# A change to a kernel

A Trainium2 kernel in Tile for eight cores. Each change is traced through the code before it is run; then its result is given, and at the end why.

## The inputs

From the reference program:

~~~python
kernel_name = 'mk_seq_preln_d1_jaxref_r8_710799'
~~~

The reference program's inputs, by name, type and shape, before any split over the cores:

~~~text
L0_attn_hidden_states: bfloat16 [8, 256, 128]
L0_attn_Wq: bfloat16 [128, 128]
L0_attn_Wk: bfloat16 [128, 128]
L0_attn_Wv: bfloat16 [128, 128]
L0_attn_Wb: bfloat16 [4, 128]
L0_attn_qconv_w: bfloat16 [128, 4]
L0_attn_kconv_w: bfloat16 [128, 4]
L0_attn_vconv_w: bfloat16 [128, 4]
L0_attn_fir_short_w: bfloat16 [4, 32, 3]
L0_attn_fir_long_w: bfloat16 [4, 32, 63]
L0_attn_gate_w1: bfloat16 [256, 160]
L0_attn_gate_b1: bfloat16 [256]
L0_attn_gate_w2: bfloat16 [16, 256]
L0_attn_log_temp: bfloat16 [4]
L0_attn_base_bias: bfloat16 [4, 4]
L0_attn_floor_raw: bfloat16 [4, 4]
L0_attn_onorm_w: bfloat16 [32]
L0_attn_Wo: bfloat16 [128, 128]
L0_ffn_Wg: bfloat16 [128, 8]
L0_ffn_W11: bfloat16 [8, 128, 256]
L0_ffn_W12: bfloat16 [8, 128, 256]
L0_ffn_W2: bfloat16 [8, 256, 128]
~~~

## The kernel

This version passes the check below.

~~~python
import numpy as np
import ml_dtypes
import concourse.bass as bass
import concourse.tile as tile
from concourse import mybir
from concourse.libnrt import PhysicalAddress, get_dma_mask_from_physical, logical_to_physical_core_id
BF = mybir.dt.bfloat16
F32 = mybir.dt.float32
ALU = mybir.AluOpType
AF = mybir.ActivationFunctionType
AX = mybir.AxisListType
EPS_LN = 1e-5
def input_shard_spec():
    return {"L0_attn_hidden_states": (("core_a", "core_b", "hbm"), None, None)}
def _consts():
    p = np.arange(128)[:, None]
    f = np.arange(128)[None, :]
    same = (p // 32) == (f // 32)
    cols = {}
    parts = []
    off = 0
    def add(name, a):
        nonlocal off
        full = np.zeros((128, a.shape[1]), np.float32)
        full[: a.shape[0]] = a
        cols[name] = (off, a.shape[0], a.shape[1])
        parts.append(full)
        off += a.shape[1]
    hs = ((p // 32) == np.arange(4)[None, :]).astype(np.float32)
    i32 = np.arange(32)[None, :]
    add("ident", (p == f).astype(np.float32))
    add("hsel", hs)
    add("negL", -(i32 < (p % 32)).astype(np.float32))
    add("r32", (i32 == (p % 32)).astype(np.float32))
    add("bd", same.astype(np.float32))
    add("maskP", ((p % 32) <= i32).astype(np.float32))
    add("negI", -(p == f).astype(np.float32))
    add("cent", (p == f) - same / 32.0)
    add("hsel32", hs / 32.0)
    add("cen128", (p == f) - np.full((128, 128), 1 / 128.0))
    add("avg", np.full((128, 128), 1 / 128.0))
    for pi in (3, 1, 0):
        for s in range(2):
            m = np.zeros((128, 32), np.float32)
            for h in range(4):
                m[h * 32:(h + 1) * 32, 8 * pi + 2 * h + s] = 1 / 32.0
            add(f"sel{pi}{s}", m)
    add("rep32", (np.arange(32)[:, None] == (f % 32)).astype(np.float32))
    add("ones", np.ones((1, 128), np.float32))
    return np.concatenate(parts, 1), cols
WARM = 6
def kernel(tc, ins, outs):
    nc = tc.nc
    g = {k.replace("L0_attn_", "a_").replace("L0_ffn_", "f_"): v[tuple(slice(None) for _ in v.shape)] for k, v in ins.items()}
    carr, ccols = _consts()
    ctab = nc.inline_tensor(carr.astype(ml_dtypes.bfloat16), name="ctab")
    CW = carr.shape[1]
    CA = 196
    V, S, P, T = nc.vector, nc.scalar, nc.gpsimd, nc.tensor
    LNEXP = "natural_log_exp_and_others"
    with tc.sbuf_pool(name="sb", bufs=1) as sb:
        ob = sb.tile([128, 2, 128], BF, name="ob")
        every = sb.tile([128, 7, 256], BF, name="every")
        with tc.manual_schedule():
            _body(tc, nc, g, ctab, ccols, CW, CA, V, S, P, T, LNEXP, sb, ob)
        _gather_to_rank0(tc, nc, ob, every, outs[0])
def _gather_to_rank0(tc, nc, ob, every, out):
    with tc.collective(replica_groups=[list(range(8))], shared_outs=[every[:]], sems=3) as cc:
        recv = cc.sems
        group = (0, 0, 0, 0, 1, 1, 2, 2)
        for arm in tc.SwitchCoreId([mybir.EngineType.Pool, mybir.EngineType.SP]):
            node, rank = arm.node_id_4, arm.logical % 8
            phys = [logical_to_physical_core_id(arm.logical - rank + r, node) for r in range(8)]
            mask = [get_dma_mask_from_physical(p, phys[0]) for p in phys]
            if rank:
                pa = PhysicalAddress.from_phys(phys[0], node_id=node)
                cc.remote_dma(every[:, rank - 1, :], ob[:].rearrange("p t d -> p (t d)"), remote_sem=recv[group[rank]], pid=pa.pnc, routing_id=pa.rid, dma_engine_mask=mask[rank])
            else:
                cc.wait_entry_barrier(synchronizes=[every[:]])
                nc.sync.dma_start(out=out[0].rearrange("(p t) d -> p (t d)", t=2), in_=ob[:].rearrange("p t d -> p (t d)"))
                for k, rs in enumerate(((1, 2, 3), (4, 5), (6, 7))):
                    lo, hi = rs[0], rs[-1] + 1
                    cc.wait_inc(recv[k], sum(mask[r].bit_count() for r in rs), acquire=[every[:, lo - 1:hi - 1]])
                    nc.sync.dma_start(out=out[lo:hi].rearrange("r (p t) d -> p r (t d)", t=2), in_=every[:, lo - 1:hi - 1])
def _body(tc, nc, g, ctab, ccols, CW, CA, V, S, P, T, LNEXP, sb, ob):
    with tc.psum_pool(name="ps", bufs=1) as pp:
        def ps(shape, dt=F32):
            return pp.tile(shape, dt, name="ps", tag="ps", bufs=8)
        late = _attn(tc, nc, g, ctab, ccols, CW, CA, V, S, P, T, LNEXP, sb, ps)
        _tail(tc, nc, g, ctab, ccols, CW, CA, V, S, P, T, LNEXP, sb, ps, ob, late)
def _attn(tc, nc, g, ctab, ccols, CW, CA, V, S, P, T, LNEXP, sb, ps):
    def st(shape, dt, name, **k):
        return sb.tile(shape, dt, name=name, **k)
    def mm(out, lhsT, rhs, start=True, stop=True):
        T.matmul(out, lhsT, rhs, start=start, stop=stop, skip_group_check=True)
    xt = st([128, 2, 128], BF, "xt")
    ct = st([128, CW], BF, "ct")
    W3 = st([128, 3, 128], BF, "W3")
    cw = st([128, 3, 4], BF, "cw")
    wb = st([4, 128], BF, "wb")
    fw = st([128, 68], BF, "fw")
    P.memset(fw[:, 0:65:64], 0.0)
    gw1 = st([128, 2, 160], BF, "gw1")
    gw2 = st([16, 256], BF, "gw2")
    b1b = st([128, 2], BF, "b1b")
    row = st([1, 36], BF, "row")
    selp = st([128, 6, 128], BF, "selp")
    P.memset(selp[:, :, 32:128], 0.0)
    onw = st([32, 1], BF, "onw")
    wo = st([128, 128], BF, "wo")
    xp = st([128, 2, 128], BF, "xp")
    wg = st([128, 8], BF, "wg")
    w11 = st([128, 8, 256], BF, "w11")
    w12 = st([128, 8, 256], BF, "w12")
    w2 = st([128, 8, 2, 128], BF, "w2")
    S.dma_start(cw[:, 0, :], g["a_kconv_w"][:, :])
    S.dma_start(row[:, 0:4], g["a_log_temp"].unsqueeze(0))
    D = nc.sync.dma_start
    D(xt[:], g["a_hidden_states"][0].rearrange("(t p) d -> p t d", p=128))
    D(W3[:, 0, :], g["a_Wk"][:, :])
    D(ct[:, 0:CA], ctab[:, 0:CA])
    D(cw[:, 1, :], g["a_vconv_w"][:, :])
    D(W3[:, 1, :], g["a_Wv"][:, :])
    D(wb[:], g["a_Wb"][:, :])
    D(cw[:, 2, :], g["a_qconv_w"][:, :])
    D(W3[:, 2, :], g["a_Wq"][:, :])
    D(fw[:, 1:64], g["a_fir_long_w"].rearrange("h d k -> (h d) k"))
    D(fw[:, 65:68], g["a_fir_short_w"].rearrange("h d k -> (h d) k"))
    D(ct[:, CA:CW], ctab[:, CA:CW])
    so = ccols["sel30"][0]
    D(selp[:, :, 0:32], ctab[:, so:so + 192].rearrange("p (a b) -> p a b", a=6))
    D(row[:, 4:20], g["a_floor_raw"].rearrange("h p -> (h p)").unsqueeze(0))
    D(row[:, 20:36], g["a_base_bias"].rearrange("h p -> (h p)").unsqueeze(0))
    D(gw1[:], g["a_gate_w1"].rearrange("(a p) c -> p a c", p=128))
    D(gw2[:], g["a_gate_w2"][:, :])
    D(b1b[:], g["a_gate_b1"].rearrange("(a p) -> p a", p=128))
    D(onw[:], g["a_onorm_w"].unsqueeze(1))
    D(wo[:], g["a_Wo"][:, :])
    D(xp[:], g["a_hidden_states"][0].rearrange("(p t) d -> p t d", t=2))
    D(wg[:], g["f_Wg"][:, :])
    D(w11[:], g["f_W11"].rearrange("e h i -> h e i"))
    D(w12[:], g["f_W12"].rearrange("e h i -> h e i"))
    D(w2[:], g["f_W2"].rearrange("e (a p) h -> p e a h", p=128))
    def C(name):
        o, rows, w = ccols[name]
        return ct[0:rows, o:o + w]
    ident = C("ident")
    warm = st([128, 512], BF, "warm")
    V.memset(warm[:], 0.0)
    one1 = st([1, 128], F32, "one1")
    P.memset(one1[:], 1.0)
    epsc = st([128, 2], F32, "epsc")
    P.memset(epsc[:, 0:1], EPS_LN)
    P.memset(epsc[:, 1:2], 1e-6)
    xnT = st([128, 3 + 256], BF, "xnT")
    PB = st([128, 4, 318], BF, "PB")
    vpad = PB[:, 3, :]
    vT = PB[:, 3, 62:318]
    P.memset(xnT[:, 0:3], 0.0)
    P.memset(PB[:, 3, 0:62], 0.0)
    km = st([128, 8, 128], BF, "km")
    PTx = st([128, 4, 2, 128], BF, "PTx")
    V.memset(km[:], 0.0)
    V.memset(PTx[:], 0.0)
    S.preload_act_table_set(LNEXP)
    wps = ps([128, 512])
    for i in range(WARM):
        mm(wps[:], warm[:, 0:128], warm[:])
    bs = st([128, 2, 6], F32, "bs")
    mv = st([128, 2, 2], F32, "mv")
    rs = st([128, 2], F32, "rs")
    for t in range(2):
        V.bn_stats(bs[:, t, :], xt[:, t, :])
    for t in range(2):
        V.bn_aggr(mv[:, t, :], bs[:, t, :])
    gr = st([1, 20], F32, "gr")
    ga = st([1, 20], F32, "ga")
    S.activation(rs[:], mv[:, :, 1], AF.Ln, bias=epsc[:, 0:1])
    V.scalar_tensor_tensor(ga[:, 0:4], row[:, 0:4], -1.0, row[:, 0:4], ALU.mult, ALU.max)
    S.activation(rs[:], rs[:], AF.Exp, scale=-0.5)
    S.activation(ga[:, 0:4], ga[:, 0:4], AF.Exp, scale=-1.0)
    xn = st([128, 2, 128], BF, "xn")
    for t in range(2):
        V.tensor_scalar(xn[:, t, :], xt[:, t, :], mv[:, t, 0:1], rs[:, t:t + 1], ALU.subtract, ALU.mult)
    dgs, wps3 = [], []
    def wtap_mm(j):
        wp = ps([128, 4, 128])
        mm(wp[:], W3[:, j, :], dgs[j][:])
        wps3.append(wp)
    def diag(j):
        dg = st([128, 4, 128], BF, f"dg{j}")
        P.affine_select(dg[:], cw[:, j, :].unsqueeze(2).to_broadcast([128, 4, 128]),
                        [[0, 4], [1, 128]], ALU.is_equal, 0.0, base=0, channel_multiplier=-1)
        dgs.append(dg)
    M17 = st([128, 32, 17], BF, "M17")
    diag(0)
    diag(1)
    P.tensor_copy(M17[:], C("r32").unsqueeze(2).to_broadcast([128, 32, 17]))
    diag(2)
    w1s = st([128, 256], BF, "w1s")
    P.memset(w1s[:], 0.0)
    nh = st([128, 8], F32, "nh")
    P.memset(nh[:], -0.5)
    Vs = st([128, 4, 316], BF, "Vs")
    P.memset(Vs[:, :, 0:60], 0.0)
    FW = st([128, 4, 17], BF, "FW")
    Wd = st([128, 4, 32, 17], BF, "Wd")
    wt = [st([128, 4, 128], BF, f"wt{j}") for j in range(3)]
    def warmers(n, N=512):
        wps = ps([128, 512])
        for _ in range(n):
            mm(wps[:, 0:N], warm[:, 0:128], warm[:, 0:N])
    wtap_mm(0)
    warmers(1)
    S.copy(wt[0][:], wps3[0][:])
    S.activation(ga[:, 0:4], ga[:, 0:4], AF.Ln, bias=1.0)
    S.preload_act_table_set("silu_and_others")
    tp = ps([128, 2, 128], BF)
    for t in range(2):
        T.transpose(tp[:, t, :], xn[:, t, :], ident)
    V.tensor_copy(xnT[:, 3:259], tp[:].rearrange("p t d -> p (t d)"))
    wbp = ps([128, 4], BF)
    wbT = st([128, 4], BF, "wbT")
    T.transpose(wbp[:], wb[:], ident[0:4, 0:4])
    wtap_mm(1)
    V.tensor_copy(wt[1][:], wps3[1][:])
    flp = []
    def fwt():
        FWp = ps([128, 4, 17])
        for s in range(4):
            for h in range(4):
                mm(FWp[32 * s:32 * s + 32, h, :], ident[:, 32 * h:32 * h + 32], fw[:, s:s + 65:4], start=(h == 0))
        S.copy(FW[:], FWp[:])
    def fwd(h, E):
        E.tensor_tensor(Wd[:, h], FW[:, h, :].unsqueeze(1).to_broadcast([128, 32, 17]), M17[:], ALU.mult)
    def vsh(x):
        vp = ps([128, 2, 256])
        for hh in range(2):
            h = 2 * x + hh
            for s in range(4):
                mm(vp[32 * s:32 * s + 32, hh, :], ident[:, 32 * h:32 * h + 32], vpad[:, 59 + s:315 + s], start=(hh == 0))
        S.copy(Vs[:, 2 * x:2 * x + 2, 60:316], vp[:])
    firq = list(range(17))
    def fill(n):
        if not flp:
            flp.append(ps([128, 2, 256]))
        fl = flp[0]
        for _ in range(n):
            if not firq:
                return
            m = firq.pop(0)
            for h in range(4):
                hs = slice(32 * h, 32 * h + 32)
                if m < 16:
                    mm(fl[hs, 1, :], Wd[:, h, :, m], Vs[:, h, 4 * m:4 * m + 256], start=(m == 0))
                else:
                    mm(fl[hs, 0, :], Wd[:, h, :, m], Vs[:, h, 60:316], start=False)
    kT = st([128, 256], BF, "kT")
    qT = st([128, 256], BF, "qT")
    cps = []
    def conv(j):
        cp = ps([128, 256])
        for t in range(4):
            mm(cp[:], wt[j][:, t, :], xnT[:, t:t + 256], start=(t == 0), stop=(t == 3))
        cps.append(cp)
    conv(0)
    S.activation(kT[:], cps[0][:], AF.Silu)
    V.tensor_copy(wbT[:], wbp[:])
    small = ps([128, 2, 2, 4])
    wtap_mm(2)
    fwt()
    fwd(0, P)
    for t in range(2):
        mm(small[:, 0, t, :], xnT[:, 3 + 128 * t:131 + 128 * t], wbT[:])
    conv(1)
    beta = st([128, 8], F32, "beta")
    S.activation(beta[:], small[:, 0].rearrange("p a b -> p (a b)"), AF.Tanh, scale=0.5)
    S.copy(wt[2][:], wps3[2][:])
    S.activation(vT, cps[1][:], AF.Silu)
    k2 = st([128, 256], BF, "k2")
    V.tensor_mul(k2[:], kT[:], kT[:])
    def gram(rhs):
        G = [ps([128, 2, 32]) for _ in range(4)]
        for t in range(2):
            for c in range(4):
                for h in range(4):
                    hs, cs = slice(32 * h, 32 * h + 32), slice(128 * t + 32 * c, 128 * t + 32 * c + 32)
                    mm(G[h][32 * c:32 * c + 32, t, :], kT[hs, cs], rhs[hs, cs])
        return G
    GQ = gram(kT)
    for t in range(2):
        mm(small[:, 1, t, :], k2[:, 128 * t:128 * t + 128], C("hsel"))
    ktp = ps([128, 2, 128], BF)
    for t in range(2):
        T.transpose(ktp[:, t, :], kT[:, 128 * t:128 * t + 128], ident)
    conv(2)
    S.activation(qT[:], cps[2][:], AF.Silu)
    S.activation(gr[:, 4:20], row[:, 4:20], AF.Tanh, scale=0.5)
    vtp = ps([128, 2, 128], BF)
    for t in range(2):
        T.transpose(vtp[:, t, :], vT[:, 128 * t:128 * t + 128], ident)
    V.tensor_scalar(beta[:], beta[:], 1.0, 0.5, ALU.add, ALU.mult)
    A1 = st([128, 4, 2, 32], F32, "A1")
    nL = C("negL").unsqueeze(1).to_broadcast([128, 2, 32])
    for h in range(4):
        V.tensor_tensor(A1[:, h], GQ[h][:], nL, ALU.mult)
    ske = st([128, 8], F32, "ske")
    V.tensor_scalar(ske[:], small[:, 1].rearrange("p a b -> p (a b)"), 1e-6, None, ALU.add)
    rk = st([128, 8], F32, "rk")
    P.tensor_tensor(rk[:], ske[:], nh[:], ALU.pow)
    P.tensor_scalar(gr[:, 4:20], gr[:, 4:20], 1.0, 0.025, ALU.add, ALU.mult)
    fwd(2, P)
    fwd(3, P)
    W = _gate_weights(tc, C, S, V, P, T, mm, ps, st, ident, gw1, gw2, b1b, row, onw, wo, xt, one1, gr, w1s)
    dd = st([128, 8], F32, "dd")
    V.reciprocal(dd[:], ske[:])
    V.tensor_mul(dd[:], dd[:], beta[:])
    X = st([128, 4, 2, 96], BF, "X", tag="X", bufs=2)
    AT = st([128, 4, 2, 32], BF, "AT", tag="AT", bufs=2)
    ddb = dd[:].rearrange("p (t h) -> p h t", t=2).unsqueeze(3).to_broadcast([128, 4, 2, 32])
    rkb = rk[:].rearrange("p (t h) -> p h t", t=2).unsqueeze(3).to_broadcast([128, 4, 2, 32])
    V.tensor_tensor(X[:, :, :, 0:32], A1[:], ddb, ALU.mult)
    V.transpose(AT[:], X[:, :, :, 0:32])
    V.tensor_tensor(X[:, :, :, 64:96], ktp[:].rearrange("p t (h d) -> p h t d", h=4), ddb, ALU.mult)
    V.tensor_mul(rk[:], rk[:], beta[:])
    V.tensor_tensor(X[:, :, :, 32:64], vtp[:].rearrange("p t (h d) -> p h t d", h=4), rkb, ALU.mult)
    kt = st([128, 2, 128], BF, "kt")
    V.tensor_copy(kt[:], ktp[:])
    q2 = st([128, 256], BF, "q2")
    V.tensor_mul(q2[:], qT[:], qT[:])
    fwd(1, V)
    V.scalar_tensor_tensor(gr[:, 0:4], row[:, 0:4], 0.0, ga[:, 0:4], ALU.max, ALU.add)
    V.tensor_scalar(gr[:, 0:4], gr[:, 0:4], 1e-4, None, ALU.add)
    V.reciprocal(gr[:, 0:4], gr[:, 0:4])
    vsh(0)
    vsh(1)
    warmers(1)
    PQ = gram(qT)
    warmers(1)
    PT = st([128, 4, 2, 32], BF, "PT")
    for h in range(4):
        S.copy(PT[:, h], PQ[h][:])
    P.tensor_tensor(PT[:].rearrange("p h t d -> p (h t) d"), PT[:].rearrange("p h t d -> p (h t) d"),
                    C("maskP").unsqueeze(1).to_broadcast([128, 8, 32]), ALU.mult)
    for c in range(4):
        q = slice(32 * c, 32 * c + 32)
        P.tensor_copy(PTx[q, :, :, q], PT[q])
    W["mm"](0)
    warmers(2)
    rq = st([128, 256], F32, "rq")
    sqe = st([128, 8], F32, "sqe")
    rqh = st([128, 2, 8], BF, "rqh")
    P4 = st([128, 2, 128, 4], BF, "P4")
    prods = st([128, 4, 4, 256], BF, "prods")
    paths = [PB[:, i, 62:318] for i in range(4)]
    P.tensor_mul(prods[:, 3, 3, :], paths[3], paths[3])
    mps = []
    for it in range(5):
        lo = 0 if it < 4 else 32
        SQ = []
        for x in range(2):
            sqt = ps([128, 2, 2, 96])
            hs = slice(2 * x, 2 * x + 2)
            for c in range(4):
                q = slice(32 * c, 32 * c + 32)
                mm(sqt[q, :, :, 32:96], ident[q, q], X[q, hs, :, 32:96], start=True, stop=False)
            for hh in range(2):
                for t in range(2):
                    for c in range(4):
                        q = slice(32 * c, 32 * c + 32)
                        mm(sqt[q, hh, t, lo:96], AT[q, 2 * x + hh, t, :], X[q, 2 * x + hh, t, lo:96], start=False)
            SQ.append(sqt)
            if x == 0 and it in (1, 2, 4):
                fill(3)
            elif x == 0 and it == 3:
                for i in range(2):
                    mps.append(ps([128, 4, 128]))
                    mm(mps[i][:], ident, C("negI").unsqueeze(1).to_broadcast([128, 4, 128]), start=True, stop=False)
        Xn = st([128, 4, 2, 96], BF, "X", tag="X", bufs=2)
        if it < 4:
            ATn = st([128, 4, 2, 32], BF, "AT", tag="AT", bufs=2)
            S.copy(Xn[:, 0:2, :, 0:32], SQ[0][:, :, :, 0:32])
            S.copy(Xn[:, 0:2, :, 32:96], SQ[0][:, :, :, 32:96])
            V.transpose(ATn[:, 0:2], Xn[:, 0:2, :, 0:32])
            V.tensor_copy(Xn[:, 2:4, :, 0:32], SQ[1][:, :, :, 0:32])
            V.transpose(ATn[:, 2:4], Xn[:, 2:4, :, 0:32])
            W["ev"](it)
            S.copy(Xn[:, 2:4, :, 32:96], SQ[1][:, :, :, 32:96])
            q = slice(32 * it, 32 * it + 32)
            V.tensor_copy(km[q, it:8:4, :], kt[q, :, :])
            AT = ATn
        else:
            V.tensor_copy(Xn[:, 0:2, :, 32:96], SQ[0][:, :, :, 32:96])
            S.copy(Xn[:, 2:4, :, 32:96], SQ[1][:, :, :, 32:96])
            fill(5)
            S.copy(P4[:, :, :, 3], vtp[:])
        X = Xn
        if it == 0:
            sq = ps([128, 2, 4])
            for t in range(2):
                mm(sq[:, t, :], q2[:, 128 * t:128 * t + 128], C("hsel"))
            V.tensor_scalar(sqe[:], sq[:].rearrange("p a b -> p (a b)"), 1e-6, None, ALU.add)
            P.tensor_tensor(sqe[:], sqe[:], nh[:], ALU.pow)
            P.tensor_copy(rqh[:, 0, :], sqe[:])
            P.tensor_tensor(rqh[:, 1, :], sqe[:], rqh[:, 0, :], ALU.subtract)
            W["norms"]()
        elif it < 3:
            W["mm"](it)
    MT = st([128, 8, 128], BF, "MT")
    Bp = ps([128, 8, 32])
    def U(h, t):
        return X[:, h, t, 32:64]
    def Wk(h, t):
        return X[:, h, t, 64:96]
    def bmm(c):
        for h in range(4):
            mm(Bp[32 * h:32 * h + 32, c, :], km[:, c, 32 * h:32 * h + 32], U(h, c // 4), start=(c == 0), stop=False)
    bmm(0)
    for t in range(2):
        for h in range(4):
            mm(mps[t][32 * h:32 * h + 32, :, 32 * h:32 * h + 32], Wk(h, t), km[:, 4 * t:4 * t + 4, 32 * h:32 * h + 32], start=False, stop=True)
        for c in range(max(1, 4 * t), min(4 * t + 4, 7)):
            bmm(c)
    fill(3)
    rqp = ps([128, 256])
    Sc = st([128, 8, 32], BF, "Sc")
    V.tensor_copy(Sc[:, 1, :], Bp[:, 0, :])
    S.mul(MT[:, 1, :], mps[0][:, 1, :], -1.0)
    S.mul(MT[:, 2:4, :], mps[0][:, 2:4, :], -1.0)
    S.mul(MT[:, 4:7, :], mps[1][:, 0:3, :], -1.0)
    SBD = st([128, 8, 128], BF, "SBD")
    Qn = st([128, 256], BF, "Qn")
    def sbd(c):
        V.tensor_tensor(SBD[:, c, :].rearrange("p (h d) -> p h d", h=4), Sc[:, c, :].unsqueeze(1).to_broadcast([128, 4, 32]),
                        C("bd").rearrange("p (h d) -> p h d", h=4), ALU.mult)
    def intra(O, part):
        for t in range(2):
            for h in range(4):
                mm(O[32 * h:32 * h + 32, 128 * t:128 * t + 128], (U, Wk)[part](h, t), PTx[:, h, t, :], start=(t == 0), stop=False)
    def squared(src):
        cpx = ps([128, 256])
        mm(cpx[:], C("cent"), src)
        s2 = st([128, 256], BF, "s2", tag="s2", bufs=4)
        S.activation(s2[:], cpx[:], AF.Square)
        return s2
    def p4(i):
        pt_ = ps([128, 2, 128], BF)
        for t in range(2):
            T.transpose(pt_[:, t, :], paths[i][:, 128 * t:128 * t + 128], ident)
        return pt_
    def step(c):
        mm(Bp[:, c, :], MT[:, c, :], Sc[:, c, :], start=False, stop=True)
    def evac(c):
        V.tensor_copy(Sc[:, c + 1, :], Bp[:, c, :])
        if c < 6:
            sbd(c + 1)
    step(1)
    sbd(1)
    for t in range(2):
        for a in range(2):
            for h in range(4):
                mm(rqp[32 * h:32 * h + 32, 128 * t:128 * t + 128], rqh[:, a, 4 * t + h:4 * t + h + 1].to_broadcast([128, 32]), ident, start=(t == 0 and a == 0))
    S.copy(rq[:], rqp[:])
    S.preload_act_table_set("gelu_and_others")
    evac(1)
    step(2)
    Qp = ps([128, 256])
    intra(Qp, 1)
    fill(2)
    evac(2)
    step(3)
    fill(17)
    S.copy(PB[:, 0:2, 62:318], flp[0][:])
    evac(3)
    V.tensor_tensor(Qn[:], qT[:], Qp[:], ALU.subtract)
    step(4)
    op = ps([128, 256])
    intra(op, 0)
    s2s = {3: squared(paths[3])}
    evac(4)
    step(5)
    s2s[1] = squared(paths[1])
    s2s[0] = squared(paths[0])
    hps = [ps([128, 256]) for _ in range(2)]
    for a in range(2):
        mm(hps[a][:], W["w1x"][:, 128 * a:128 * a + 128], xnT[:, 3:259], start=True, stop=False)
    evac(5)
    step(6)
    for c in range(1, 7):
        mm(op[:, 32 * c:32 * c + 32], SBD[:, c, :], Qn[:, 32 * c:32 * c + 32], start=False)
    stp = ps([128, 256])
    for n, pi in enumerate((3, 1, 0)):
        mm(stp[:], selp[:, 2 * n, :], paths[pi], start=(n == 0), stop=False)
    evac(6)
    for h in range(4):
        hs = slice(32 * h, 32 * h + 32)
        mm(op[hs, 224:256], Sc[hs, 7, :], Qn[hs, 224:256], start=False)
    dT = paths[2]
    V.tensor_tensor(dT, op[:], rq[:], ALU.mult)
    for n, pi in enumerate((3, 1, 0)):
        mm(stp[:], selp[:, 2 * n + 1, :], s2s[pi][:], start=False, stop=(n == 2))
    s2d = squared(dT)
    stt = st([128, 256], BF, "stt")
    V.tensor_copy(stt[:], stp[:])
    for a in range(2):
        cs = slice(128 * a, 128 * a + 128)
        mm(hps[a][:], W["w1d"][:, 0, cs], dT, start=False, stop=False)
        mm(hps[a][:], W["w1s"][:, cs], stt[:], start=False, stop=False)
    return dict(locals())
def _tail(tc, nc, g, ctab, ccols, CW, CA, V, S, P, T, LNEXP, sb, ps, ob, L):
    st, mm, C, ident, W, paths, PB, dT, squared, s2d, P4, xp, epsc, wg, w11, w12, w2, p4, warm, prods, hps, vtp = (
        L[k] for k in "st mm C ident W paths PB dT squared s2d P4 xp epsc wg w11 w12 w2 p4 warm prods hps vtp".split())
    def warmers(n, N=512):
        wps = ps([128, 512])
        for _ in range(n):
            mm(wps[:, 0:N], warm[:, 0:128], warm[:, 0:N])
    hmT = st([128, 2, 256], BF, "hmT")
    p40 = p4(0)
    p41 = p4(1)
    S.copy(P4[:, :, :, 0], p40[:])
    lgp = ps([128, 2, 16])
    for t in range(2):
        mm(lgp[:, t, :], C("ones"), W["brow"][:], start=(t == 0), stop=False)
    for a in range(2):
        cs = slice(128 * a, 128 * a + 128)
        mm(hps[a][:], W["w1d"][:, 1, cs], s2d[:], start=False, stop=True)
        S.activation(hmT[:, a, :], hps[a][:], AF.Gelu, bias=W["b1"][:, a:a + 1])
    S.preload_act_table_set(LNEXP)
    p42 = p4(2)
    Gp = ps([128, 2, 4, 4, 4])
    def gmm(i, j):
        for t in range(2):
            for a, b in ({(i, j), (j, i)}):
                mm(Gp[:, t, a, b, :], prods[:, i, j, 128 * t:128 * t + 128], C("hsel32"))
    for i, j in ((0, 0), (0, 3)):
        P.tensor_mul(prods[:, i, j, :], paths[i], paths[j])
    P.tensor_mul(prods[:, 1, 3, :], paths[1], paths[3])
    V.tensor_tensor(prods[:, 2, :, :], PB[:, :, 62:318], dT.unsqueeze(1).to_broadcast([128, 4, 256]), ALU.mult)
    V.tensor_tensor(prods[:, 1, 0:2, :], PB[:, 0:2, 62:318], paths[1].unsqueeze(1).to_broadcast([128, 2, 256]), ALU.mult)
    V.tensor_copy(P4[:, :, :, 2], p42[:])
    V.tensor_copy(P4[:, :, :, 1], p41[:])
    for i, j in ((3, 3), (0, 0), (0, 3), (2, 0), (2, 1), (2, 2), (2, 3)):
        gmm(i, j)
    for t in range(2):
        for a in range(2):
            mm(lgp[:, t, :], hmT[:, a, 128 * t:128 * t + 128], W["w2T"][:, a, :], start=False, stop=(a == 1))
    for i, j in ((1, 0), (1, 1), (1, 3)):
        gmm(i, j)
    warmers(10)
    lgv = lgp[:].rearrange("p t (h k) -> p (t h) k", h=4)
    mx = st([128, 8], F32, "mx")
    V.tensor_reduce(mx[:], lgv, AX.X, ALU.max)
    lg = st([128, 8, 4], F32, "lg")
    V.tensor_tensor(lg[:], lgv, mx[:].unsqueeze(2).to_broadcast([128, 8, 4]), ALU.subtract)
    ex = st([128, 8, 4], F32, "ex")
    S.activation(ex[:], lg[:], AF.Exp)
    Gs_ = st([128, 2, 4, 4, 4], F32, "Gsb")
    V.tensor_scalar(Gs_[:], Gp[:], 1e-5, None, ALU.add)
    se = st([128, 8], F32, "se")
    V.reduce_sum(se[:], ex[:], axis=AX.X)
    fl = st([128, 8, 4], F32, "fl")
    V.tensor_tensor(fl[:], W["floor"].rearrange("p (h k) -> p h k", h=4).unsqueeze(1).to_broadcast([128, 2, 4, 4]),
                    se[:].unsqueeze(2).to_broadcast([128, 8, 4]), ALU.mult)
    w4 = st([128, 8, 4], F32, "w4")
    V.tensor_max(w4[:], ex[:], fl[:])
    ww = st([128, 8, 4, 4], F32, "ww")
    V.tensor_tensor(ww[:], w4[:].unsqueeze(2).to_broadcast([128, 8, 4, 4]), w4[:].unsqueeze(3).to_broadcast([128, 8, 4, 4]), ALU.mult)
    wwv = ww[:].rearrange("p (t h) i j -> p t (i j) h", t=2)
    wg_ = st([128, 8, 16], F32, "wgr")
    V.tensor_tensor(wg_[:].rearrange("p (t h) k -> p t k h", t=2), wwv, Gs_[:].rearrange("p t i j h -> p t (i j) h"), ALU.mult)
    ms = st([128, 8], F32, "ms")
    V.reduce_sum(ms[:], wg_[:], axis=AX.X)
    S.activation(ms[:], ms[:], AF.Ln)
    S.activation(ms[:], ms[:], AF.Exp, scale=-0.5)
    w4n = st([128, 8, 4], BF, "w4n")
    V.tensor_tensor(w4n[:], w4[:], ms[:].unsqueeze(2).to_broadcast([128, 8, 4]), ALU.mult)
    pr = st([128, 2, 128, 4], BF, "pr")
    ytp = [ps([128, 128]) for _ in range(2)]
    yacc = [ps([128, 128]) for _ in range(2)]
    xcp = [ps([128, 256]) for _ in range(2)]
    for x in xcp:
        mm(x[:], C("cen128"), W["xT"][:], start=True, stop=False)
    for t in range(2):
        mm(yacc[t][:], ident, xp[:, t, :], start=True, stop=False)
    ynT = st([128, 256], BF, "ynT")
    for t in range(2):
        V.tensor_tensor(pr[:, t].rearrange("p (h d) k -> p h d k", h=4), P4[:, t].rearrange("p (h d) k -> p h d k", h=4),
                        w4n[:, 4 * t:4 * t + 4, :].unsqueeze(2).to_broadcast([128, 4, 32, 4]), ALU.mult)
        for i in range(4):
            mm(ytp[t][:], pr[:, t, :, i], ident, start=(i == 0), stop=(i == 3))
        (S.copy if t == 0 else V.tensor_copy)(ynT[:, 128 * t:128 * t + 128], ytp[t][:])
    for x in xcp:
        mm(x[:], W["woTc"][:], ynT[:], start=False, stop=True)
    warmers(1)
    sqx = st([128, 256], BF, "sqx")
    S.activation(sqx[:], xcp[0][:], AF.Square)
    xhl = st([128, 2, 256], BF, "xhl")
    V.tensor_copy(xhl[:, 0, :], xcp[1][:])
    V.tensor_tensor(xhl[:, 1, :], xcp[1][:], xhl[:, 0, :], ALU.subtract)
    rlp = ps([128, 2, 8])
    vrp = ps([128, 258])
    mm(vrp[:, 0:256], C("avg"), sqx[:])
    for t in range(2):
        mm(vrp[:, 256 + t:257 + t], sqx[:, 128 * t:128 * t + 128], C("avg")[:, 0:1], start=False)
    for a in range(2):
        for t in range(2):
            mm(rlp[:, t, :], xhl[:, a, 128 * t:128 * t + 128], wg[:], start=(a == 0 and t == 0), stop=(a == 1))
    for t in range(2):
        mm(yacc[t][:], ynT[:, t:256:2], W["woT"][:], start=False, stop=False)
    warmers(3)
    rsr = st([128, 258], F32, "rsr")
    S.activation(rsr[:], vrp[:], AF.Ln, bias=epsc[:, 0:1])
    S.activation(rsr[:], rsr[:], AF.Exp, scale=-0.5)
    rst = rsr[:, 256:258]
    top = st([128, 2, 8], F32, "top")
    for t in range(2):
        V.max(top[:, t, :], rlp[:, t, :])
    rl = st([128, 2, 8], F32, "rl")
    V.tensor_tensor(rl[:], rlp[:], top[:, :, 0:1].to_broadcast([128, 2, 8]), ALU.subtract)
    rm = st([128, 2, 8], F32, "rm")
    V.tensor_tensor(rm[:], rlp[:], top[:, :, 1:2].to_broadcast([128, 2, 8]), ALU.is_ge)
    re_ = st([128, 2, 8], F32, "re")
    for t in range(2):
        S.activation(re_[:, t, :], rl[:, t, :], AF.Exp, scale=rst[:, t:t + 1])
    S.preload_act_table_set("silu_and_others")
    xmT = st([128, 256], BF, "xmT")
    V.tensor_tensor(xmT[:], xcp[1][:], rsr[:, 0:256], ALU.mult)
    rem = st([128, 2, 8], F32, "rem")
    rz = st([128, 2], F32, "rz")
    rd = st([128, 2], F32, "rd")
    sc = st([128, 2, 8], BF, "sc")
    V.tensor_tensor(rem[:], re_[:], rm[:], ALU.mult)
    V.reduce_sum(rz[:], re_[:], axis=AX.X)
    V.reduce_sum(rd[:], rem[:], axis=AX.X)
    V.scalar_tensor_tensor(rd[:], rz[:], 1e-8, rd[:], ALU.mult, ALU.add)
    V.reciprocal(rd[:], rd[:])
    V.tensor_tensor(sc[:], rem[:], rd[:].unsqueeze(2).to_broadcast([128, 2, 8]), ALU.mult)
    xs = st([128, 8, 256], BF, "xs")
    sgs = {}
    def gate(e):
        gpx = ps([128, 2, 256])
        for a in range(2):
            mm(gpx[:, a, :], w11[:, e, 128 * a:128 * a + 128], xmT[:])
        sg = st([128, 2, 256], BF, "sg", tag="sg", bufs=8)
        S.activation(sg[:], gpx[:], AF.Silu)
        sgs[e] = sg
    def srep(e, sbp, o):
        for j in range(2):
            for t in range(2):
                T.transpose(sbp[:, o + j, 128 * t:128 * t + 128], sc[:, t, e + j:e + j + 1].to_broadcast([128, 128]), ident)
    def xscale(e, sbp, o):
        V.tensor_tensor(xs[:, e:e + 2, :], xmT[:].unsqueeze(1).to_broadcast([128, 2, 256]), sbp[:, o:o + 2, :], ALU.mult)
    ffs = {}
    def value(e, how="v"):
        vpx = ps([128, 2, 256])
        for a in range(2):
            mm(vpx[:, a, :], w12[:, e, 128 * a:128 * a + 128], xs[:, e, :], start=(a == 0))
        ff = st([128, 2, 256], BF, "ff", tag="ff", bufs=8)
        src = vpx
        if how != "v":
            src = st([128, 2, 256], BF, "vb", tag="vb", bufs=4)
            S.copy(src[:], vpx[:])
        (P if how == "p" else V).tensor_tensor(ff[:], sgs[e][:], src[:], ALU.mult)
        ffs[e] = ff
    def down(e, last=False):
        for t in range(2):
            for a in range(2):
                mm(yacc[t][:], ffs[e][:, a, t:256:2], w2[:, e, a, :], start=False, stop=(last and a == 1))
    for e in range(4):
        gate(e)
    sb0 = ps([128, 4, 256], BF)
    srep(0, sb0, 0)
    srep(2, sb0, 2)
    xscale(0, sb0, 0)
    xscale(2, sb0, 2)
    gate(4)
    value(0)
    value(1, "p")
    gate(5)
    down(0)
    sb1 = ps([128, 4, 256], BF)
    srep(4, sb1, 0)
    srep(6, sb1, 2)
    value(2)
    xscale(4, sb1, 0)
    gate(6)
    value(3)
    xscale(6, sb1, 2)
    down(2)
    value(4)
    gate(7)
    down(1)
    value(5, "p")
    down(3)
    value(6)
    down(4)
    value(7, "a")
    down(5)
    down(6)
    down(7, last=True)
    V.tensor_copy(ob[:, 0, :], yacc[0][:])
    S.copy(ob[:, 1, :], yacc[1][:])
def _gate_weights(tc, C, S, V, P, T, mm, ps, st, ident, gw1, gw2, b1b, row, onw, wo, xt, one1, gr, w1s):
    W = {}
    W["w1x"] = st([128, 256], BF, "w1x")
    W["w1s"] = w1s
    W["w1d"] = st([128, 2, 256], BF, "w1d")
    W["w2T"] = st([128, 2, 16], BF, "w2T")
    W["b1"] = st([128, 2], F32, "b1")
    W["woT"] = st([128, 128], BF, "woT")
    W["woTc"] = st([128, 128], BF, "woTc")
    W["xT"] = st([128, 256], BF, "xT")
    W["brow"] = st([1, 16], BF, "brow")
    rt = st([128, 21], F32, "rt")
    w2s = st([128, 32], F32, "w2s")
    P.tensor_copy(W["b1"][:], b1b[:])
    wrep = st([128, 2, 2, 4, 32], BF, "wrep")
    for a in range(2):
        for s in range(2):
            P.tensor_copy(wrep[:, a, s, :, :], gw1[:, a, 144 + s:152:2].unsqueeze(2).to_broadcast([128, 4, 32]))
    bank = {}
    def norms():
        mm(bank[0][:, 288:308], one1[:], gr[:], start=False)
    def wmm(i):
        if i == 0:
            b1 = ps([128, 512])
            for t in range(2):
                mm(b1[:, 128 * t:128 * t + 128], xt[:, t, :], ident, start=(t == 0))
            for a in range(2):
                mm(b1[:, 256 + 16 * a:272 + 16 * a], gw2[:, 128 * a:128 * a + 128], ident[0:16, 0:16], start=False)
            mm(b1[:, 308:309], C("rep32"), onw[:], start=False)
            b2 = ps([128, 2, 2, 128])
            for a in range(2):
                mm(b2[:, 0, a, :], gw1[:, a, 0:128], ident, start=(a == 0))
            for a in range(2):
                mm(b2[0:32, 1, a, :], gw1[:, a, 128:160], ident, start=False)
            bank[0], bank[1] = b1, b2
        elif i == 1:
            wop = ps([128, 2, 128])
            mm(wop[:, 0, :], wo[:], ident, start=True)
            mm(wop[:, 1, :], wo[:], C("cen128"), start=False)
            bank[2] = wop
        else:
            wdp = ps([128, 2, 256])
            for a in range(2):
                for s in range(2):
                    mm(wdp[:, s, 128 * a:128 * a + 128], wrep[:, a, s, :, :], ident, start=(a == 0 and s == 0))
            bank[3] = wdp
    def evac(i):
        if i == 0:
            S.copy(W["w1x"][:], bank[1][:, 0].rearrange("p a b -> p (a b)"))
            S.copy(W["w1s"][0:32, :], bank[1][0:32, 1].rearrange("p a b -> p (a b)"))
        elif i == 1:
            S.copy(W["xT"][:], bank[0][:, 0:256])
            S.copy(w2s[:], bank[0][:, 256:288])
            S.copy(rt[:], bank[0][:, 288:309])
        elif i == 2:
            S.activation(W["woT"][:], bank[2][:, 0, :], AF.Copy, scale=rt[:, 20:21])
            S.activation(W["woTc"][:], bank[2][:, 1, :], AF.Copy, scale=rt[:, 20:21])
            V.tensor_tensor(W["w2T"][:].rearrange("p a (h k) -> p a h k", h=4), w2s[:].rearrange("p (a h k) -> p a h k", a=2, h=4),
                            rt[:, 0:4].unsqueeze(1).unsqueeze(3).to_broadcast([128, 2, 4, 4]), ALU.mult)
            V.tensor_tensor(W["brow"][:].rearrange("p (h k) -> p h k", h=4), row[:, 20:36].rearrange("p (h k) -> p h k", h=4),
                            rt[0:1, 0:4].unsqueeze(2).to_broadcast([1, 4, 4]), ALU.mult)
        else:
            S.mul(W["w1d"][:], bank[3][:], 1.0 / 32.0)
    W["norms"] = norms
    W["mm"], W["ev"] = wmm, evac
    W["floor"] = rt[:, 4:20]
    return W
~~~

## The check

Each version is built for the chip and then run in the instruction-level simulator with its race detector on. The run must end, and the outputs must be finite and agree with the reference within bounds. A version can fail by a data race, a semaphore race, a deadlock, NaN or inf, wrong values, a read of memory that it has not written, or a refusal by the build. The simulator fills memory that was never written with NaN and refuses most reads of bytes that still belong to an earlier tile. Tile gives a tile its slot at its first write; tiles of one tag take their slots in the order in which the code first writes them, while other ready work may be reordered; a deadlock over slots is found when the kernel is built. The race detector takes semaphore waits and drains, with what follows from them, as order. Queue order serves between TensorE's matmuls and transposes, except in the row-tile case below; on another engine it does not order a compute instruction's write after an earlier compute instruction's read, whatever the distance. It also counts as data races, when nothing orders them, two engines on one PSUM bank and 32-partition quadrant, reads included; two matmuls from different row tiles of one tiling mode into one bank and quadrant; and two Pool instructions in which different Q7 cores both read or both write the same 16 partitions, the cores being counted from each operand's start partition. A wait on an engine's compute instruction covers its earlier compute instructions. Most reads of SBUF or PSUM bytes last written under another tensor's name are refused, padding included.

## Change 1, to the kernel above

~~~diff
--- before.py
+++ after.py
@@ -49,6 +49,11 @@
     add("ones", np.ones((1, 128), np.float32))
     return np.concatenate(parts, 1), cols
 WARM = 6
+SEQ = (
+    "g2 g1 g0 r1 r0 s2 x1 g4 x0 s0 r2 g3 s4 x2 r3 s3 v0 x3 v1 s1 v5 p0 v3 c1 g5 p3 v2 c5 v4 p1 g6 s5 p4 v7 d0 s6 g7 "
+    "p2 p5 c7 v6 d1 s7 p6 d3 d2 d4 p7 d5 d6 d7 "
+)
+HOW = "vpvvvpva"
 def kernel(tc, ins, outs):
     nc = tc.nc
     g = {k.replace("L0_attn_", "a_").replace("L0_ffn_", "f_"): v[tuple(slice(None) for _ in v.shape)] for k, v in ins.items()}
@@ -311,7 +316,7 @@
     P.tensor_scalar(gr[:, 4:20], gr[:, 4:20], 1.0, 0.025, ALU.add, ALU.mult)
     fwd(2, P)
     fwd(3, P)
-    W = _gate_weights(tc, C, S, V, P, T, mm, ps, st, ident, gw1, gw2, b1b, row, onw, wo, xt, one1, gr, w1s)
+    W = _gate_weights(tc, C, S, V, P, T, mm, ps, st, ident, gw1, gw2, b1b, row, onw, wo, xt, one1, gr, w1s, wg)
     dd = st([128, 8], F32, "dd")
     V.reciprocal(dd[:], ske[:])
     V.tensor_mul(dd[:], dd[:], beta[:])
@@ -462,6 +467,7 @@
                 mm(rqp[32 * h:32 * h + 32, 128 * t:128 * t + 128], rqh[:, a, 4 * t + h:4 * t + h + 1].to_broadcast([128, 32]), ident, start=(t == 0 and a == 0))
     S.copy(rq[:], rqp[:])
     S.preload_act_table_set("gelu_and_others")
+    W["router"]()
     evac(1)
     step(2)
     Qp = ps([128, 256])
@@ -577,34 +583,37 @@
     pr = st([128, 2, 128, 4], BF, "pr")
     ytp = [ps([128, 128]) for _ in range(2)]
     yacc = [ps([128, 128]) for _ in range(2)]
-    xcp = [ps([128, 256]) for _ in range(2)]
-    for x in xcp:
-        mm(x[:], C("cen128"), W["xT"][:], start=True, stop=False)
+    xca = [ps([128, 128]) for _ in range(2)]
+    xcb = ps([128, 256])
+    rlp = ps([128, 2, 8])
+    mm(xcb[:], C("cen128"), W["xT"][:], start=True, stop=False)
+    for t in range(2):
+        mm(xca[t][:], C("cen128"), W["xT"][:, 128 * t:128 * t + 128], start=True, stop=False)
+        for a in range(2):
+            mm(rlp[:, t, :], W["xT"][:, 128 * t:128 * t + 128], W["wgh"][:, a, :], start=(t == 0 and a == 0), stop=False)
     for t in range(2):
         mm(yacc[t][:], ident, xp[:, t, :], start=True, stop=False)
     ynT = st([128, 256], BF, "ynT")
+    sqx = st([128, 256], BF, "sqx")
     for t in range(2):
         V.tensor_tensor(pr[:, t].rearrange("p (h d) k -> p h d k", h=4), P4[:, t].rearrange("p (h d) k -> p h d k", h=4),
                         w4n[:, 4 * t:4 * t + 4, :].unsqueeze(2).to_broadcast([128, 4, 32, 4]), ALU.mult)
         for i in range(4):
             mm(ytp[t][:], pr[:, t, :, i], ident, start=(i == 0), stop=(i == 3))
         (S.copy if t == 0 else V.tensor_copy)(ynT[:, 128 * t:128 * t + 128], ytp[t][:])
-    for x in xcp:
-        mm(x[:], W["woTc"][:], ynT[:], start=False, stop=True)
-    warmers(1)
-    sqx = st([128, 256], BF, "sqx")
-    S.activation(sqx[:], xcp[0][:], AF.Square)
-    xhl = st([128, 2, 256], BF, "xhl")
-    V.tensor_copy(xhl[:, 0, :], xcp[1][:])
-    V.tensor_tensor(xhl[:, 1, :], xcp[1][:], xhl[:, 0, :], ALU.subtract)
-    rlp = ps([128, 2, 8])
+    for t in range(2):
+        cs = slice(128 * t, 128 * t + 128)
+        mm(xca[t][:], W["woTc"][:], ynT[:, cs], start=False, stop=True)
+        S.activation(sqx[:, cs], xca[t][:], AF.Square)
+    for t in range(2):
+        for a in range(2):
+            mm(rlp[:, t, :], ynT[:, 128 * t:128 * t + 128], W["woh"][:, a, :], start=False, stop=(a == 1))
+    mm(xcb[:], W["woTc"][:], ynT[:], start=False, stop=True)
     vrp = ps([128, 258])
-    mm(vrp[:, 0:256], C("avg"), sqx[:])
-    for t in range(2):
-        mm(vrp[:, 256 + t:257 + t], sqx[:, 128 * t:128 * t + 128], C("avg")[:, 0:1], start=False)
-    for a in range(2):
-        for t in range(2):
-            mm(rlp[:, t, :], xhl[:, a, 128 * t:128 * t + 128], wg[:], start=(a == 0 and t == 0), stop=(a == 1))
+    for t in range(2):
+        cs = slice(128 * t, 128 * t + 128)
+        mm(vrp[:, cs], C("avg"), sqx[:, cs], start=(t == 0))
+        mm(vrp[:, 256 + t:257 + t], sqx[:, cs], C("avg")[:, 0:1], start=False)
     for t in range(2):
         mm(yacc[t][:], ynT[:, t:256:2], W["woT"][:], start=False, stop=False)
     warmers(3)
@@ -619,88 +628,59 @@
     V.tensor_tensor(rl[:], rlp[:], top[:, :, 0:1].to_broadcast([128, 2, 8]), ALU.subtract)
     rm = st([128, 2, 8], F32, "rm")
     V.tensor_tensor(rm[:], rlp[:], top[:, :, 1:2].to_broadcast([128, 2, 8]), ALU.is_ge)
-    re_ = st([128, 2, 8], F32, "re")
-    for t in range(2):
-        S.activation(re_[:, t, :], rl[:, t, :], AF.Exp, scale=rst[:, t:t + 1])
+    re_ = st([128, 2, 2, 8], F32, "re")
+    for t in range(2):
+        S.activation(re_[:, 0, t, :], rl[:, t, :], AF.Exp, scale=rst[:, t:t + 1])
     S.preload_act_table_set("silu_and_others")
     xmT = st([128, 256], BF, "xmT")
-    V.tensor_tensor(xmT[:], xcp[1][:], rsr[:, 0:256], ALU.mult)
-    rem = st([128, 2, 8], F32, "rem")
-    rz = st([128, 2], F32, "rz")
+    V.tensor_tensor(xmT[:], xcb[:], rsr[:, 0:256], ALU.mult)
+    rz = st([128, 2, 2], F32, "rz")
     rd = st([128, 2], F32, "rd")
     sc = st([128, 2, 8], BF, "sc")
-    V.tensor_tensor(rem[:], re_[:], rm[:], ALU.mult)
+    V.tensor_tensor(re_[:, 1], re_[:, 0], rm[:], ALU.mult)
     V.reduce_sum(rz[:], re_[:], axis=AX.X)
-    V.reduce_sum(rd[:], rem[:], axis=AX.X)
-    V.scalar_tensor_tensor(rd[:], rz[:], 1e-8, rd[:], ALU.mult, ALU.add)
-    V.reciprocal(rd[:], rd[:])
-    V.tensor_tensor(sc[:], rem[:], rd[:].unsqueeze(2).to_broadcast([128, 2, 8]), ALU.mult)
+    V.scalar_tensor_tensor(rd[:], rz[:, 0, :], 1e-8, rz[:, 1, :], ALU.mult, ALU.add)
+    V.tensor_tensor(sc[:], re_[:, 1], rd[:].unsqueeze(2).to_broadcast([128, 2, 8]), ALU.divide)
     xs = st([128, 8, 256], BF, "xs")
-    sgs = {}
+    gs, sgs, ss, vs, ffs = {}, {}, {}, {}, {}
     def gate(e):
-        gpx = ps([128, 2, 256])
+        gs[e] = ps([128, 2, 256])
         for a in range(2):
-            mm(gpx[:, a, :], w11[:, e, 128 * a:128 * a + 128], xmT[:])
-        sg = st([128, 2, 256], BF, "sg", tag="sg", bufs=8)
-        S.activation(sg[:], gpx[:], AF.Silu)
-        sgs[e] = sg
-    def srep(e, sbp, o):
+            mm(gs[e][:, a, :], w11[:, e, 128 * a:128 * a + 128], xmT[:])
+    def silu(e):
+        sgs[e] = st([128, 2, 256], BF, "sg", tag="sg", bufs=8)
+        S.activation(sgs[e][:], gs[e][:], AF.Silu)
+    def srep(r):
+        ss[r] = ps([128, 2, 256], BF)
         for j in range(2):
             for t in range(2):
-                T.transpose(sbp[:, o + j, 128 * t:128 * t + 128], sc[:, t, e + j:e + j + 1].to_broadcast([128, 128]), ident)
-    def xscale(e, sbp, o):
-        V.tensor_tensor(xs[:, e:e + 2, :], xmT[:].unsqueeze(1).to_broadcast([128, 2, 256]), sbp[:, o:o + 2, :], ALU.mult)
-    ffs = {}
-    def value(e, how="v"):
-        vpx = ps([128, 2, 256])
+                T.transpose(ss[r][:, j, 128 * t:128 * t + 128], sc[:, t, 2 * r + j:2 * r + j + 1].to_broadcast([128, 128]), ident)
+    def xscale(r):
+        V.tensor_tensor(xs[:, 2 * r:2 * r + 2, :], xmT[:].unsqueeze(1).to_broadcast([128, 2, 256]), ss[r][:], ALU.mult)
+    def value(e):
+        vs[e] = ps([128, 2, 256])
         for a in range(2):
-            mm(vpx[:, a, :], w12[:, e, 128 * a:128 * a + 128], xs[:, e, :], start=(a == 0))
-        ff = st([128, 2, 256], BF, "ff", tag="ff", bufs=8)
-        src = vpx
-        if how != "v":
-            src = st([128, 2, 256], BF, "vb", tag="vb", bufs=4)
-            S.copy(src[:], vpx[:])
-        (P if how == "p" else V).tensor_tensor(ff[:], sgs[e][:], src[:], ALU.mult)
-        ffs[e] = ff
-    def down(e, last=False):
+            mm(vs[e][:, a, :], w12[:, e, 128 * a:128 * a + 128], xs[:, e, :])
+    def vcopy(e):
+        vb = st([128, 2, 256], BF, "vb", tag="vb", bufs=4)
+        S.copy(vb[:], vs[e][:])
+        vs[e] = vb
+    def prod(e):
+        ffs[e] = st([128, 2, 256], BF, "ff", tag="ff", bufs=8)
+        E = {"v": V, "a": V, "p": P}[HOW[e]]
+        E.tensor_tensor(ffs[e][:], sgs[e][:], vs[e][:], ALU.mult)
+    left = list(range(8))
+    def down(e):
+        left.remove(e)
         for t in range(2):
             for a in range(2):
-                mm(yacc[t][:], ffs[e][:, a, t:256:2], w2[:, e, a, :], start=False, stop=(last and a == 1))
-    for e in range(4):
-        gate(e)
-    sb0 = ps([128, 4, 256], BF)
-    srep(0, sb0, 0)
-    srep(2, sb0, 2)
-    xscale(0, sb0, 0)
-    xscale(2, sb0, 2)
-    gate(4)
-    value(0)
-    value(1, "p")
-    gate(5)
-    down(0)
-    sb1 = ps([128, 4, 256], BF)
-    srep(4, sb1, 0)
-    srep(6, sb1, 2)
-    value(2)
-    xscale(4, sb1, 0)
-    gate(6)
-    value(3)
-    xscale(6, sb1, 2)
-    down(2)
-    value(4)
-    gate(7)
-    down(1)
-    value(5, "p")
-    down(3)
-    value(6)
-    down(4)
-    value(7, "a")
-    down(5)
-    down(6)
-    down(7, last=True)
+                mm(yacc[t][:], ffs[e][:, a, t:256:2], w2[:, e, a, :], start=False, stop=(not left and a == 1))
+    steps = dict(g=gate, s=silu, r=srep, x=xscale, v=value, c=vcopy, p=prod, d=down)
+    for o in SEQ.split():
+        steps[o[0]](int(o[1:]))
     V.tensor_copy(ob[:, 0, :], yacc[0][:])
     S.copy(ob[:, 1, :], yacc[1][:])
-def _gate_weights(tc, C, S, V, P, T, mm, ps, st, ident, gw1, gw2, b1b, row, onw, wo, xt, one1, gr, w1s):
+def _gate_weights(tc, C, S, V, P, T, mm, ps, st, ident, gw1, gw2, b1b, row, onw, wo, xt, one1, gr, w1s, wg):
     W = {}
     W["w1x"] = st([128, 256], BF, "w1x")
     W["w1s"] = w1s
@@ -711,7 +691,8 @@
     W["woTc"] = st([128, 128], BF, "woTc")
     W["xT"] = st([128, 256], BF, "xT")
     W["brow"] = st([1, 16], BF, "brow")
-    rt = st([128, 21], F32, "rt")
+    rt = st([128, 32], F32, "rt")
+    wgh = st([128, 2, 8], BF, "wgh")
     w2s = st([128, 32], F32, "w2s")
     P.tensor_copy(W["b1"][:], b1b[:])
     wrep = st([128, 2, 2, 4, 32], BF, "wrep")
@@ -729,6 +710,7 @@
             for a in range(2):
                 mm(b1[:, 256 + 16 * a:272 + 16 * a], gw2[:, 128 * a:128 * a + 128], ident[0:16, 0:16], start=False)
             mm(b1[:, 308:309], C("rep32"), onw[:], start=False)
+            mm(b1[:, 312:320], C("cen128"), wg[:], start=False)
             b2 = ps([128, 2, 2, 128])
             for a in range(2):
                 mm(b2[:, 0, a, :], gw1[:, a, 0:128], ident, start=(a == 0))
@@ -753,7 +735,9 @@
         elif i == 1:
             S.copy(W["xT"][:], bank[0][:, 0:256])
             S.copy(w2s[:], bank[0][:, 256:288])
-            S.copy(rt[:], bank[0][:, 288:309])
+            S.copy(rt[:], bank[0][:, 288:320])
+            P.tensor_copy(wgh[:, 0, :], rt[:, 24:32])
+            P.tensor_tensor(wgh[:, 1, :], rt[:, 24:32], wgh[:, 0, :], ALU.subtract)
         elif i == 2:
             S.activation(W["woT"][:], bank[2][:, 0, :], AF.Copy, scale=rt[:, 20:21])
             S.activation(W["woTc"][:], bank[2][:, 1, :], AF.Copy, scale=rt[:, 20:21])
@@ -763,6 +747,16 @@
                             rt[0:1, 0:4].unsqueeze(2).to_broadcast([1, 4, 4]), ALU.mult)
         else:
             S.mul(W["w1d"][:], bank[3][:], 1.0 / 32.0)
+    def router():
+        rp = ps([128, 8])
+        for a in range(2):
+            mm(rp[:], wo[:], wgh[:, a, :], start=(a == 0), stop=(a == 1))
+        rm = st([128, 8], F32, "rwm")
+        S.activation(rm[:], rp[:], AF.Copy, scale=rt[:, 20:21])
+        W["woh"] = woh = st([128, 2, 8], BF, "woh")
+        P.tensor_copy(woh[:, 0, :], rm[:])
+        P.tensor_tensor(woh[:, 1, :], rm[:], woh[:, 0, :], ALU.subtract)
+    W["router"], W["wgh"] = router, wgh
     W["norms"] = norms
     W["mm"], W["ev"] = wmm, evac
     W["floor"] = rt[:, 4:20]
~~~

### Trace

1. Hunks in order.
 - `SEQ`, `HOW`: module strings that drive the expert phase.
 - `_gate_weights` gains the argument `wg`.
 - `W["router"]()` is called after `S.copy(rq[:], rqp[:])`. It takes one `ps` tile and adds SBUF tiles `rwm`, `woh`.
 - Tail: `xcp` becomes `xca[0..1]` and `xcb`. `rlp` is accumulated from `xT` and `ynT`, and `sqx` and `vrp` are split per half.
 - Router softmax: `re_` becomes [128,2,2,8], and a divide replaces reciprocal and multiply.
 - Expert phase: gate, silu, srep, xscale, value, vcopy, prod and down become separate steps.
 - `_gate_weights`: `rt` grows from 21 to 32 columns, `wgh` is new, one matmul writes `b1[:, 312:320]`, and the copy becomes `S.copy(rt[:], bank[0][:, 288:320])`.

2. Are there enough `ps` slots in the tail? By code order the first writes are `xcb`, `xca[0]`, `rlp`, `xca[1]`, `yacc[0]`, `yacc[1]`, `ytp[0]`, `ytp[1]`: eight tiles. Earlier tiles are last read before that: `lgp` by `mx` and `lg`, `Gp` by `Gs_`, `p40`/`p41`/`p42` by the copies into `P4`, `hps` by the Gelu. None of those readers depends on these matmuls. `vrp` is the ninth and needs a slot back. `ytp[0]` is read by `S.copy` into `ynT`, which precedes everything `vrp` needs, and the `xca` tiles are read by the squares. No cycle arises.

3. Does `SEQ` exhaust the slots? `yacc` holds two throughout. `g2 g1 g0 r1 r0` brings the total to 7, `s2 x1` to 5, `g4` 6, `x0 s0` 4, `r2 g3` 6, `s4 x2` 4, `r3 s3` 4, `v0 x3 v1` 5, `s1` 4, `v5` 5, `p0` 4, `v3 c1` 4, `g5 p3` 4, `v2 c5` 4, `v4` 5 (`p1` reads the SBUF copy), `g6` 6, `s5 p4` 4, `v7` 5, `s6` 4, `g7` 5, `p2` 4, `c7` 3, `v6` 4, `s7` 3, `p6` 2. The peak is 7 of 8.

4. Does each step follow its producers? `v0`,`v1` follow `x0`; `v3`,`v2` follow `x1`; `v5`,`v4` follow `x2`; `v7`,`v6` follow `x3`. `p1`, `p5`, `p7` follow `c1`, `c5`, `c7`, and every `p` follows its `s`. Each `d` follows its `p`, and `d7` is last, so `not left` gives stop there. `HOW = "vpvvvpva"` puts Pool on experts 1 and 5 only, and both read the SBUF `vb`, so Pool touches no PSUM.

5. Is the router algebra right? `wop[:, 0, :]` is `wo.T @ I`, and `yacc` uses `ynT.T @ woT`, so the output is yn·wo.T. Router weights per input dimension are therefore wo.T·(centred wg), scaled by the onorm column. `mm(rp[:], wo[:], wgh[:, a, :])` computes wo.T @ wgh. `rt[:, 20:21]` is column 308, the repeated `onw`, as before. `wgh` is cen128·wg split into high and residual parts. The `xT` term adds the residual stream with the same `wgh`. Values agree up to rounding.

6. Do the start flags hurt? `rlp` starts only at t=0, a=0. By the Trainium skill's PSUM page, a first matmul clears the bits of the whole bank and later ones overwrite where a bit is clear, so the t=1 columns are overwritten first and then summed. `vrp` behaves the same way. `value` starts at both a; the second start clears bits only, and a=0 is already complete.

7. Who writes every column that the widened copy reads? `S.copy(rt[:], bank[0][:, 288:320])` reads 32 columns. The writers of that tile `b1` are:
 - `xt` matmuls at 128t: columns 0–255.
 - `gw2` at 256 and 272: columns 256–287.
 - `norms`: `bank[0][:, 288:308]`, columns 288–307, issued at it=0 before `evac(1)` at it=1.
 - `rep32`: `b1[:, 308:309]`, column 308.
 - the new one: `b1[:, 312:320]`, columns 312–319.

 Columns 309, 310 and 311 have no writer. The removed copy stopped at 309 exactly and so never read past its writers.

8. Could something else have filled 309–311 under this name? `b1` is allocated inside `wmm(0)`, its handle is kept only as `bank[0]`, and every write to it is listed above. The `start=(t == 0)` matmul clears the written bits over the bank but writes no data outside its own output; the PSUM page says that bytes of the region it does not write keep their old data. The slot is one of eight that many tiles have passed through before (`warmers`, `GQ`, `cps`, `vsh`, `gram(qT)`), so those three words per partition hold an earlier tile's bytes, or the initial fill if none reached that far. Either way the activation reads bytes not written under `b1`. That `rt[:, 21:24]` is never used afterwards does not help, since the read itself is refused.

9. Remaining places. The `rp` slot: live then are `Bp`, `flp`, `mps` and the just-read `rqp`, so there is room. `wgh` is written by Pool from SBUF `rt`, legal and on matching partitions. `ALU.divide` on the Vector engine with a broadcast SBUF operand: the Trainium skill lists iterative divide ALU operations for that engine and nothing forbids this form. `rz` reduces [128,2,2,8] to [128,2,2], so shapes match.

10. Weighing. Slots, step order, algebra and flags close. The copy of columns 288–319 over a three-column hole is met on every schedule, at the second iteration of the solve loop, long before any tail code. The forecast is a refused read of unwritten or another tile's PSUM bytes.

Verdict before the run: it reads memory that it has not written, or goes out of bounds (chance of passing: 6 in 100).

### Result

The version read memory that it had not written, or went out of bounds.

~~~text
concourse.bass_interp.WorkerFailure: Worker process crashed during simulation: 1 (exit code 1), 2 (exit code 1), 3 (exit code 1), 4 (exit code 1), 5 (exit code 1), 6 (exit code 1), 7 (exit code 1), 8 (exit code 1)
Worker 1 raised RuntimeError: Attempt to read data for psum tensor ps_438 (id: 27) accessed memory that's potentially conflicting with
- ps_378 (line 93, id: 20)
(The other workers' errors are in this exception's `raised`, and on stderr.)
~~~

## Trying a fix

Steps 7 and 8 found this. `ps_438` (id 27) fits `b1`, and `ps_378` (id 20) fits the second `vsh` tile, counting `ps` tiles from one; line 93 is likely the shared `ps` helper. Packing the router columns at 309 removes the hole without an extra write.

~~~diff
--- before.py
+++ after.py
@@ -692,5 +692,5 @@
     W["xT"] = st([128, 256], BF, "xT")
     W["brow"] = st([1, 16], BF, "brow")
-    rt = st([128, 32], F32, "rt")
+    rt = st([128, 29], F32, "rt")
     wgh = st([128, 2, 8], BF, "wgh")
     w2s = st([128, 32], F32, "w2s")
@@ -711,5 +711,5 @@
                 mm(b1[:, 256 + 16 * a:272 + 16 * a], gw2[:, 128 * a:128 * a + 128], ident[0:16, 0:16], start=False)
             mm(b1[:, 308:309], C("rep32"), onw[:], start=False)
-            mm(b1[:, 312:320], C("cen128"), wg[:], start=False)
+            mm(b1[:, 309:317], C("cen128"), wg[:], start=False)
             b2 = ps([128, 2, 2, 128])
             for a in range(2):
@@ -736,7 +736,7 @@
             S.copy(W["xT"][:], bank[0][:, 0:256])
             S.copy(w2s[:], bank[0][:, 256:288])
-            S.copy(rt[:], bank[0][:, 288:320])
-            P.tensor_copy(wgh[:, 0, :], rt[:, 24:32])
-            P.tensor_tensor(wgh[:, 1, :], rt[:, 24:32], wgh[:, 0, :], ALU.subtract)
+            S.copy(rt[:], bank[0][:, 288:317])
+            P.tensor_copy(wgh[:, 0, :], rt[:, 21:29])
+            P.tensor_tensor(wgh[:, 1, :], rt[:, 21:29], wgh[:, 0, :], ALU.subtract)
         elif i == 2:
             S.activation(W["woT"][:], bank[2][:, 0, :], AF.Copy, scale=rt[:, 20:21])
~~~

The copy now reads 29 columns: 20 from `norms`, one from `rep32` and eight from the router matmul, all written under `b1`. Columns 0 to 20 of `rt` keep their meaning, and both `wgh` operations follow the move to 21. The odd fp32 start is element-aligned, and no tile or slot is added. The remaining risk is a later fault hidden by the early stop, in the router divide or the expert sequence; neither shows one on a recount. Chance of passing: 87 in 100.

The patched version stopped with an error in the simulator.

~~~text
concourse.bass_interp.WorkerFailure: Worker process crashed during simulation: 1 (exit code 1), 2 (exit code 1), 3 (exit code 1), 4 (exit code 1), 5 (exit code 1), 6 (exit code 1), 7 (exit code 1), 8 (exit code 1)
Worker 1 raised NotImplementedError: DVE TensorTensor wait:S[DVE_88]>=94 out=[dt.bfloat16@sc_1132_set:[[16, 128], [1, 16]]] in=[dt.float32@re_1124_set+16:[[32, 128], [1, 16]], dt.float32@rd_1131_set:[[2, 128], [1, 2], [0, 8]]] op=AluOpType.divide  update:S[DVE_88]++1 layer=timed_kernel: divide has no VectorE implementation on trn2 (neuron-cc rejects it); use GpSimd
(The other workers' errors are in this exception's `raised`, and on stderr.)
~~~

### A second try, on top of the first

The first fault is gone: the run passes the `rt` copy and reaches the router softmax, where a fault that it hid shows. The message names a DVE TensorTensor that writes bf16 `sc` from `re_` at offset 16, which is `re_[:, 1]`, and from `rd` broadcast over eight columns, with `op=AluOpType.divide`. That is the line `V.tensor_tensor(sc[:], re_[:, 1], ..., ALU.divide)`, put there by the change in place of a reciprocal and a multiply. Divide has no VectorE implementation on trn2, so step 9 was wrong to accept it. The repair must form the same quotient with supported operations. `V.reciprocal` on `rd` followed by `ALU.mult` does so, as the passing kernel did, and adds no hop to another engine. No other `ALU.divide` is printed.

~~~diff
--- before.py
+++ after.py
@@ -641,5 +641,6 @@
     V.reduce_sum(rz[:], re_[:], axis=AX.X)
     V.scalar_tensor_tensor(rd[:], rz[:, 0, :], 1e-8, rz[:, 1, :], ALU.mult, ALU.add)
-    V.tensor_tensor(sc[:], re_[:, 1], rd[:].unsqueeze(2).to_broadcast([128, 2, 8]), ALU.divide)
+    V.reciprocal(rd[:], rd[:])
+    V.tensor_tensor(sc[:], re_[:, 1], rd[:].unsqueeze(2).to_broadcast([128, 2, 8]), ALU.mult)
     xs = st([128, 8, 256], BF, "xs")
     gs, sgs, ss, vs, ffs = {}, {}, {}, {}, {}
~~~

The passing kernel ran the same in-place reciprocal and broadcast multiply on fp32 `rd`, so both operations are supported and ordered. The fused sums `rz` and the masked half of `re_` stay as the change made them, and rounding moves by far less than bf16 `sc` keeps. What is left unproven is the expert sequence after this line; its slots peak at seven of eight by step 3, and the build already accepted them. Values through `woh` remain a small risk. Chance of passing: 90 in 100.

The patched version passed the check.

The run confirms both repairs together: the packed router columns leave the `rt` copy no gap, and the reciprocal with a multiply supplies the quotient. The patched version was not run on a chip. It cures both faults, adds no order beyond what its data needs, and gives up the single `ALU.divide`. The expert sequence and the `woh` path passed with the whole, so no hunk is proven alone. The first try was wrong to say that the router divide shows no fault on a recount: the second run stopped on it. No other place shows either slip.

## Why change 1 failed

The rule that decides the first fault comes from the check's description and the message: most reads of bytes last written under another tensor's name are refused, padding included. Before the change `288:309` took in exactly the 21 columns that `norms` and `rep32` had written.

The second fault has its own rule, given by the second message: `ALU.divide` has no VectorE implementation on trn2. The passing kernel kept clear of it by using `V.reciprocal` and a multiply.

On a chip the stale words of the first fault would land in `rt[:, 21:24]`. The failing version uses only `rt` columns 0–3, 4–19, 20 and 24–31, and the PSUM page says that unwritten bytes keep readable old data, so there only the checker objects. No chip run shows this. For the divide, the message says that neuron-cc rejects it.

The trace in hindsight. Step 7 decided the first failure, and its list of writers holds. Step 8 left open whether the words held an earlier tile's bytes or the initial fill; the message settles it for an earlier tile. Step 3's slot count recounts to a peak of 7 of 8. Step 9 is false where it says that nothing forbids `ALU.divide` on the Vector engine: an iterative divide among that engine's ALU operations does not make a `tensor_tensor` divide available, and the second run stopped on it. Step 10's forecast was right for the first fault but did not foresee the one behind it. The patched version uses `V.reciprocal` and a multiply, and passes.

To carry over. When a change widens a read of a tile, as here the copy that evacuates a PSUM tile, list the writers under that tile's name of every column in the range; the checker refuses most reads of a gap whose bytes still belong to an earlier tile, such as this copy, even if the copied values are never used. Check separately that each newly used ALU operation exists on its engine, since the first stop hides such a fault.
